# A change to a kernel

A Trainium2 kernel in raw Bass for eight cores. Each change is traced through the code before it is run; then its result is given, and at the end why.

## The inputs

From the reference program:

~~~python
kernel_name = 'mk_sandwich_d1_jaxref_1024_862c37'
def setup_inputs(seed: int = 0):
    np.random.seed(seed)
    _w = jnp.asarray
    def _L0_attn_setup():
        import jax, jax.numpy as jnp
        import numpy as np
        B, T = (4, 4096)
        D_MODEL, N_HEADS = (1024, 16)
        N_SINKS, WINDOW = (4, 512)
        D_HEAD = D_MODEL // N_HEADS
        key = jax.random.key(seed)
        k1, k2, k3, k4, k5 = jax.random.split(key, 5)
        s = D_MODEL ** (-0.5)
        x = jax.random.normal(k1, (B, T, D_MODEL), dtype=jnp.float32)
        Wq = jax.random.normal(k2, (D_MODEL, D_MODEL), dtype=jnp.float32) * s
        Wk = jax.random.normal(k3, (D_MODEL, D_MODEL), dtype=jnp.float32) * s
        Wv = jax.random.normal(k4, (D_MODEL, D_MODEL), dtype=jnp.float32) * s
        Wo = jax.random.normal(k5, (D_MODEL, D_MODEL), dtype=jnp.float32) * s
        return {'x': x, 'Wq': Wq, 'Wk': Wk, 'Wv': Wv, 'Wo': Wo}
    _L0_attn_in = _L0_attn_setup()
    def _L0_ffn_setup():
        import jax, jax.numpy as jnp
        import numpy as np
        def _bitlinear(x, w_latent):
            scale = jax.lax.stop_gradient(jnp.clip(jnp.mean(jnp.abs(w_latent), axis=1, keepdims=True), 1e-05, None))
            tern = jnp.clip(jnp.round(w_latent / scale), -1.0, 1.0)
            w = w_latent + jax.lax.stop_gradient(tern - w_latent)
            return x @ (w * scale).T
        key = jax.random.key(seed)
        ks = jax.random.split(key, 6)
        dim, hidden, rank = (1024, 4096, 16)
        B, S = (4, 4096)
        x = jax.random.normal(ks[0], (B, S, dim), dtype=jnp.float32)
        w_fc = 0.02 * jax.random.normal(ks[1], (hidden, dim), dtype=jnp.float32)
        w_proj = 0.02 * jax.random.normal(ks[2], (dim, hidden), dtype=jnp.float32)
        u = 0.02 * jax.random.normal(ks[3], (hidden, rank), dtype=jnp.float32)
        v = 0.02 * jax.random.normal(ks[4], (rank, dim), dtype=jnp.float32)
        fast_b = jax.random.normal(ks[5], (rank, rank), dtype=jnp.float32)
        gate = jnp.float32(0.05)
        return {'x': x, 'fast_b': fast_b, 'w_fc': w_fc, 'w_proj': w_proj, 'u': u, 'v': v, 'gate': gate}
    _L0_ffn_in = _L0_ffn_setup()
    _d = {
        "L0_attn_x": _L0_attn_in["x"],
        "L0_attn_Wq": _L0_attn_in["Wq"],
        "L0_attn_Wk": _L0_attn_in["Wk"],
        "L0_attn_Wv": _L0_attn_in["Wv"],
        "L0_attn_Wo": _L0_attn_in["Wo"],
        "L0_ffn_fast_b": _L0_ffn_in["fast_b"],
        "L0_ffn_w_fc": _L0_ffn_in["w_fc"],
        "L0_ffn_w_proj": _L0_ffn_in["w_proj"],
        "L0_ffn_u": _L0_ffn_in["u"],
        "L0_ffn_v": _L0_ffn_in["v"],
        "L0_ffn_gate": _L0_ffn_in["gate"],
    }
    _x0 = _d["L0_attn_x"]
    _d["L0_attn_x"] = jax.random.normal(jax.random.fold_in(jax.random.key(seed), 1), (2, 16384, 1024), dtype=_x0.dtype)
    del _x0
    return _d
~~~

## The kernel

This version passes the check below. Parts that the changes do not touch are left out, as marked.

~~~python
import numpy as np
from contextlib import ExitStack
import concourse.bass as bass
import concourse.mybir as mybir
from concourse.bass_utils import run_bass_kernel_spmd
F32 = mybir.dt.float32
BF16 = mybir.dt.bfloat16
FP8 = mybir.dt.float8e4
AF = mybir.ActivationFunctionType
ALU = mybir.AluOpType
AX = mybir.AxisListType
B, T, D = 2, 16384, 1024
HF, R = 4096, 16
NH, DH, SINKS, WIN, CTX = 16, 64, 4, 512, 516
# ... lines 15 to 19 left out
TOK = NIN + NACT
EPS = 1e-5
NEG = -1.0e9
TT = 512
NTILE = TOK // TT
NSUB = TT // 128
NI = TOK // 128
ROWB = TOK - 256
DCN = D // 128
HCN = HF // 128
# ... lines 30 to 63 left out
STEP_D = {4: 0, 7: 1, 9: 2, 11: 3}
# ... lines 65 to 74 stand in the diff
    t_mw = DI("mw", [128, CTX])
# ... lines 76 to 83 left out
    t_wpj = DI("wpj", [D, HF])
    t_u = DI("u", [128, NFU * R])
    t_v = DI("v", [R, D])
# ... lines 87 to 92 stand in the diff
        s_fc = sbuf("Sfc", [128, DCN * HF], BF16)
        s_pj = sbuf("Spj", [128, HCN * D], FP8)
        hsc2 = sbuf("hsc2", [128, NFU], F32)
        oscb = sbuf("oscb", [128, D], F32)
        cvec = sbuf("cvecs", [128, 8], F32)
        identb = sbuf("identb", [128, 128], BF16)
        identf = sbuf("identf", [128, 128], F32)
        r2 = sbuf("r2", [128, HCN * TT], BF16)
        xnT = sbuf("xnT", [128, DCN * TT], BF16)
# ... lines 102 to 109 stand in the diff
        lv2 = sbuf("lv2", [128, NI], F32)
        rs1 = sbuf("rs1", [128, NI], F32)
        rs2 = sbuf("rs2", [128, NI], F32)
# ... lines 113 to 135 left out
        with ExitStack() as actx:
# ... lines 137 to 139 left out
            QA = asb("QA", [128, 256], BF16)
            QB = asb("QB", [128, DCN * NH], BF16)
            KS = asb("KS", [128, DCN * SINKS], BF16)
            VS = asb("VS", [SINKS, D], BF16)
# ... lines 144 to 160 left out
            with ExitStack() as kctx:
                ksb = lambda n, s, dt: kctx.enter_context(
                    nc.sbuf_tensor(n, s, dt))
                KT = ksb("KT", [128, 2 * WIN], BF16)
# ... lines 165 to 169 left out
        fcb = [octx.enter_context(nc.psum_tensor(f"fcb{i}", [128, 512], F32))
               for i in range(3)]
        pjp = octx.enter_context(nc.psum_tensor("pjp", [128, 1024], F32))
        xp = octx.enter_context(nc.psum_tensor("xp", [128, 1024], F32))
        pt = octx.enter_context(nc.psum_tensor("pt", [128, 1024], BF16))
        pjb = [pjp[:, 0:512], pjp[:, 512:1024]]
# ... lines 176 to 192 left out
        yy = xy[2:4]
# ... lines 194 to 197 left out
        xA = ctxT[:, 2 * D:4 * D].bitcast(F32)
# ... lines 199 to 204 stand in the diff
            return xne[i - 6] if i in (6, 7) else xn[i % 2][:]
        def turn_bank(i):
            return (pt[:] if i < NSUB else
                    (pjb[0].bitcast(BF16), pjb[1].bitcast(BF16), pt[:],
                     xb[0])[i - NSUB])
        sem = lambda n: octx.enter_context(nc.semaphore(n))
# ... lines 211 to 219 left out
        d_xs = [sem("d_xs0"), sem("d_xs1")]
        d_xt = [sem("d_xt0"), sem("d_xt1")]
        d_xr = [sem("d_xr0"), sem("d_xr1")]
        d_out = [sem("d_out0"), sem("d_out1")]
# ... lines 224 to 246 left out
        a_osc = sem("a_osc")
# ... lines 248 to 272 left out
        p_fc = sem("p_fc")
        a_rl = sem("a_rl")
        v_r2 = sem("v_r2")
        a_r2 = sem("a_r2")
        p_pj = sem("p_pj")
        v_x1 = sem("v_x1")
        a_x1 = sem("a_x1")
        v_xn = sem("v_xn")
# ... lines 281 to 283 left out
        v_y = sem("v_y")
        v_st = sem("v_st")
        v_y2 = sem("v_y2")
        a_y2 = sem("a_y2")
# ... lines 288 to 293 stand in the diff
        @block.sync
        def _(sync):
# ... lines 296 to 308 left out
            def wload(n):
                if n < NFU:
                    src = t_wfc[n * 128:(n + 1) * 128, :]
                else:
                    q, k = divmod(n - NFU, 4)
                    src = t_wpj[q * 128:(q + 1) * 128, k * D:(k + 1) * D]
                sync.dma_start(stg[SLOT[n]][:], src).then_inc(
                    d_stg[SLOT[n]], 16)
            def load(dst, i, landed):
# ... lines 318 to 330 left out
            def turn(i):
                s = i % NSUB
                sync.dma_start_transpose(
                    xnT3[:, :, s * 128:s * 128 + 128], xn_of(i)
                ).then_inc(d_xt[i % 2], 16)
            def after_norm1(i):
                if i >= NI:
                    return
                sync.wait_ge(v_xn, i + 1)
                if i % NSUB == 0:
                    sync.wait_ge(p_fc, HCN * (i // NSUB))
                turn(i)
                if i + 2 < NI:
                    load(xs[i % 2], i + 2, d_xs[i % 2])
            def after_norm2(i):
                sync.wait_ge(v_out, i + 1)
                sync.dma_start(t_out[i * 128:(i + 1) * 128, :], yy[i % 2][:]
# ... lines 348 to 353 stand in the diff
                    h = 4 * q + STEP_D[s]
                    sync.wait_ge(v_pn, h + 1)
                    if h > 0:
                        sync.wait_ge(p_o, h)
                    else:
                        sync.wait_ge(v_pad, 1)
                    sync.dma_start_transpose(
                        PT[:].rearrange("p (c t) -> p c t", t=128), Pb[:]
                    ).then_inc(d_pt, 16)
# ... lines 363 to 378 left out
            for m in range(NUNIT):
# ... lines 380 to 389 left out
                if m == USERS[8][-1]:
                    load(xs[1], 9, d_xs[1])
                if m == USERS[1][-1]:
# ... lines 393 to 417 stand in the diff
                sync.dma_start(t_out[TOK - 128:TOK, cols], yy[1][:, cols]
                               ).then_inc(d_out[1], 16)
            sync.wait_ge(d_out[0], 16 * (NI // 2))
            sync.wait_ge(d_out[1], 16 * (NI // 2) + 16)
        @block.gpsimd
        def _(gp):
            def rows(g):
                if g > 1:
                    gp.wait_ge(v_lnr, g - 1)
                gp.dma_start(crow[g % 2][0:GROWS[g], :],
                             t_ctx[g * 128:g * 128 + GROWS[g], :]
                             ).then_inc(d_row[g % 2], 16)
# ... lines 430 to 435 stand in the diff
                inst.then_inc(g_own, 1)
                gp.wait_ge(g_own, own[0])
            def group(g):
                gp.wait_ge(a_abs, GRP * g + GRP)
# ... lines 440 to 458 left out
                else:
# ... lines 460 to 470 left out
                    gp.tensor_scalar(nthr[:, q:q + 1], thr[:, q:q + 1], -1.0,
                                     None, ALU.mult).then_inc(g_thr, 1)
            gp.dma_start(identb[:], t_id[:, :]).then_inc(d_cst, 16)
            gp.wait_ge(d_us, 16)
# ... lines 475 to 486 stand in the diff
            weights(1, piece(t_wq, 0))
            for q in range(4):
                gp.wait_ge(p_k, 2 * q + 2)
                weights(3 * q + 2, piece(t_wv, q))
                gp.wait_ge(p_q, q + 1)
# ... lines 492 to 508 left out
        def _(te):
            def turn(i):
                te.wait_ge(v_xn, i + 1)
                if 0 < i < NSUB:
                    te.wait_ge(a_xt, i)
                if i == NSUB:
                    te.wait_ge(v_lr, NFU)
                if i == 2:
                    te.wait_ge(a_ut, 1)
                for dc in range(DCN):
                    tr = te.transpose(turn_bank(i)[:, dc * 128:dc * 128 + 128],
                                      xn_of(i)[:, dc * 128:dc * 128 + 128],
                                      identb[:])
                tr.then_inc(p_xt, 1)
# ... lines 523 to 534 left out
            def fc(j, hc):
# ... lines 536 to 540 left out
                elif j == 1:
                    if hc > 2 and hc % 2 == 1:
                        te.wait_ge(a_rl, n - 2)
                    elif hc > 2:
                        te.wait_ge(v_r2, hc // 2 - 1)
                elif n - 3 >= 2 * HCN:
# ... lines 547 to 552 stand in the diff
                        bank,
                        s_fc[:, dci * HF + hc * 128:dci * HF + hc * 128 + 128],
                        xnT[:, dci * TT:(dci + 1) * TT],
                        start=(dci == 0), stop=(dci == DCN - 1))
                mm.then_inc(p_fc, 1)
            def proj_part(i, half, lo, hi, dst):
                j, s = divmod(i, NSUB)
                for hc in range(lo, hi):
                    if s == 0 and half == 0 and j == 0:
                        te.wait_ge(a_r2, hc + 1)
# ... lines 563 to 570 stand in the diff
                                   hc * TT + s * 128 + 128],
                        spj_even[:, hc // 2, hc % 2,
# ... lines 573 to 575 left out
            def proj(i, half):
                n = 2 * i + half
                if i < NSUB:
                    if i > 1:
                        te.wait_ge(v_y, n - 3)
                    else:
                        te.wait_ge(a_rl, 2 * HCN)
                        te.wait_ge(v_r2, HCN // 2)
                    proj_part(i, 1, 0, HCN, pjb[i % 2]).then_inc(p_pj, 2)
# ... lines 585 to 590 stand in the diff
                if g > 0:
# ... lines 592 to 817 left out
            for n in range(NUNIT):
# ... lines 819 to 837 left out
                if n >= NFU + 16:
# ... lines 839 to 841 left out
                    mm = proj_part(m // 4, 0, m % 4 * 8, m % 4 * 8 + 8,
# ... lines 843 to 848 left out
            for j in range(NTILE):
                i = NSUB * j
                if j > 1:
                    rows_in(j)
                    for hc in range(HCN):
# ... lines 854 to 867 stand in the diff
            def settled(inst):
                own[0] += 1
                inst.then_inc(a_own, 1)
                sc.wait_ge(a_own, own[0])
# ... lines 872 to 875 left out
            def rstd1(i):
                sc.wait_ge(v_x1, i + 1)
                rstd(rs1[:, i:i + 1], lv1[:, i:i + 1],
                     mv1[:, 2 * i + 1:2 * i + 2]).then_inc(a_x1, 1)
            def rstd2(i):
                sc.wait_ge(v_y2, i + 1)
                rstd(rs2[:, i:i + 1], lv2[:, i:i + 1],
                     mv2[:, 2 * i + 1:2 * i + 2]).then_inc(a_y2, 1)
            def turned(i):
                s = i % NSUB
                sc.wait_ge(p_xt, i + 1)
                sc.activation(xnT3[:, :, s * 128:s * 128 + 128],
                              turn_bank(i).rearrange("p (c t) -> p c t",
                                                     t=128),
                              AF.Copy).then_inc(a_xt, 1)
            def relu(j, hc):
                n = HCN * j + hc
                if 1 < n < HCN + 2:
                    sc.wait_ge(a_r2, n - 1)
                elif HCN < n < 2 * HCN + 2 and hc % 2 == 0:
# ... lines 896 to 901 stand in the diff
                    sc.wait_ge(g_thr, hc // GRP + 1)
                sc.wait_ge(p_fc, n + 1)
                bank = late[hc % 3] if j == 1 else fcb[n % 3][:, 0:TT]
                scale = thr if j == 0 or (j == 1 and hc % 2 == 0) else hsc2
                sc.activation(rpp[n % 2][:], bank, AF.Relu,
                              scale=scale[:, hc:hc + 1]).then_inc(a_rl, 1)
            def square(j, hc):
# ... lines 909 to 920 left out
                sc.wait_ge(a_rl, HCN * j + hc + 1)
                sc.activation(squares(j)[:, hc * TT:(hc + 1) * TT],
                              rpp[hc % 2][:], AF.Square).then_inc(a_r2, 1)
            def second(hc):
# ... lines 925 to 930 stand in the diff
                              pt[:].rearrange("p (c t) -> p c t", t=128),
                              AF.Copy).then_inc(a_ev, 1)
            def abssum(n):
# ... lines 934 to 936 left out
                sc.activation(absd[:], stg[SLOT[n]][:], AF.Abs,
                              accum_out=wsum[:, n:n + 1],
                              saturate=False).then_inc(a_abs, 1)
# ... lines 940 to 1113 left out
                    ut_copy(n // GRP + 1)
# ... lines 1115 to 1143 stand in the diff
            settled(sc.activation(nmean[:, 1:2], nmean[:, 0:1], AF.Copy,
                                  scale=rs2[:, NI - 1:NI]))
            sc.activation(yy[1][:, 512:1024], yy[1][:, 512:1024], AF.Identity,
                          scale=rs2[:, NI - 1:NI],
                          bias=nmean[:, 1:2]).then_inc(a_half, 1)
# ... lines 1149 to 1154 stand in the diff
                ve.wait_ge(v_own, own[0])
# ... lines 1156 to 1183 left out
            def norm1(i):
                stats1(i)
                apply1(i)
            def scaled(i, half):
                n = 2 * i + half
                cols = slice(512 * half, 512 * half + 512)
                if half == 0 and i > 1:
                    ve.wait_ge(d_out[i % 2], 16 * (i // 2))
                if i < NSUB and half == 0:
                    src = held[i]
                    ve.wait_ge(p_early, i + 1)
                else:
                    src = pjb[i % 2] if i < NSUB else pjb[half]
                    ve.wait_ge(p_pj, n + 1)
# ... lines 1198 to 1210 stand in the diff
                                         mv2[:, 2 * i:2 * i + 1],
                                         rs2[:, i:i + 1],
                                         ALU.subtract, ALU.mult))
            def plus_x(i):
                ve.wait_ge(d_xr[i % 2], 16 * (i // 2 + 1)
                           + (16 if i == NI - 2 else 0))
                ve.tensor_tensor(yy[i % 2][:], yy[i % 2][:], xr[i % 2][:],
                                 ALU.add).then_inc(v_out, 1)
# ... lines 1219 to 1225 left out
            def last_rows(i):
# ... lines 1227 to 1235 left out
                for half in range(2):
                    cols = slice(512 * half, 512 * half + 512)
# ... lines 1238 to 1242 left out
            def square(j, hc):
                n = HCN * j + hc
                ve.wait_ge(a_rl, n + 1)
                if j == 1 and hc in (1, 29):
                    m = NFU if hc == 1 else NUNIT
                    for k in range(m - 3, m):
                        if k in BY_PE:
                            ve.wait_ge(p_un, EVAC[k])
                        else:
                            ve.wait_ge(d_tr[k % 3], TURN_AT[k])
                bank = late[hc % 3] if j == 1 else fcb[n % 3][:, 0:TT]
                ve.tensor_tensor(squares(j)[:, hc * TT:(hc + 1) * TT], bank,
                                 rpp[n % 2][:], ALU.mult).then_inc(v_r2, 1)
            def cut(n):
# ... lines 1257 to 1280 left out
                ve.scalar_tensor_tensor(dst, stg[SLOT[n]][:],
# ... lines 1282 to 1287 stand in the diff
                settled(ve.bn_stats(ast6[0:n, 6:12], src[:, 512:1024]))
                ve.bn_aggr(amv[0:n, 2 * g:2 * g + 2],
# ... lines 1290 to 1350 left out
            def attend_end(t):
                q, s = divmod(t - T_QUAD, QSTEPS)
                if 0 <= t < NG:
                    ln_end(t)
                elif 0 <= q < 4 and s in STEP_S:
                    weights_of(4 * q + STEP_S[s])
                elif t == T_NORM:
                    residual_end(0, yA, xA)
                elif t == T_NORM + 1:
                    residual_end(1, yB[:], xB)
            def attend(t):
                if 0 <= t < NG:
                    ln(t)
                elif T_QUAD <= t < T_LAST:
                    q, s = divmod(t - T_QUAD, QSTEPS)
                    if s in STEP_S:
                        scores(4 * q + STEP_S[s])
                elif t == T_LAST:
                    row_scores()
                elif t == T_NORM:
                    residual(0, yA)
                elif t == T_NORM + 1:
                    residual(1, yB[:])
# ... lines 1374 to 1395 left out
                    apply1(STATS[n])
# ... lines 1397 to 1451 stand in the diff
    x = np.ascontiguousarray(np.asarray(L0_attn_x, dtype=np.float32))
# ... lines 1453 to 1475 left out
    for core in range(8):
# ... lines 1477 to 1490 left out
        cs = np.arange(SINKS)[None, :]
# ... lines 1492 to 1504 left out
    for core in range(8):
# ... lines 1506 to 1513 left out
~~~

## The check

Each version is built for the chip and then run in the instruction-level simulator with its race detector on. The run must end, and the outputs must be finite and agree with the reference within bounds. A version can fail by a data race, a semaphore race, a deadlock, NaN or inf, wrong values, a read of memory that it has not written, or a refusal by the build. The simulator fills memory that was never written with NaN and refuses most reads of bytes that still belong to an earlier tile. The race detector takes semaphore waits and drains, with what follows from them, as order. Queue order serves between TensorE's matmuls and transposes, except in the row-tile case below; on another engine it does not order a compute instruction's write after an earlier compute instruction's read, whatever the distance. It also counts as data races, when nothing orders them, two engines on one PSUM bank and 32-partition quadrant, reads included; two matmuls from different row tiles of one tiling mode into one bank and quadrant; and two Pool instructions in which different Q7 cores both read or both write the same 16 partitions, the cores being counted from each operand's start partition. A wait on an engine's compute instruction covers its earlier compute instructions. Most reads of SBUF or PSUM bytes last written under another tensor's name are refused, padding included.

## Change 1, to the kernel above

~~~diff
--- before.py
+++ after.py
@@ -65,10 +65,28 @@
 STEP_O = {7: 0, 9: 1, 11: 2, 12: 3}
 def fc_step(j, hc):
     return 16 * (j - 2) + hc // 4 - 1
-def proj_step(j, s, half):
-    return 16 * (j - 2) + 7 + 2 * s + half
+def proj_step(j, k):
+    return 16 * (j - 2) + 7 + k
+NPROD = 7
+SUM_AD, ONLY_A, SUM_AB, DIF_BD, ONLY_D, SUM_CD, DIF_CA = range(NPROD)
+COMBOS = [(ALU.add, (0, 0), (1, 1)),
+          (ALU.subtract, (0, 1), (1, 1)),
+          (None, (1, 1), None),
+          (ALU.add, (1, 0), (1, 1)),
+          (ALU.subtract, (1, 0), (0, 0)),
+          (None, (0, 0), None),
+          (ALU.add, (0, 0), (0, 1))]
+STAGED = [(0, 1), (1, 1), (0, 2), (2, 1), (3, 1), (4, 1), (4, 2)]
+NSTAGE = 5
+NRING = 3
+STEP_AFTER = {1: 0, 3: 1, 4: 2, 6: 3, 8: 4, 10: 5, 11: 6, 13: 7}
+def product(j, p):
+    return NPROD * (j - 2) + p
+def groups_to(j, p, pr):
+    return 2 * product(j, p) + pr + 1
 def build_nc():
-    nc = bass.Bass("TRN2", target_bir_lowering=False)
+    nc = bass.Bass("TRN2", target_bir_lowering=False,
+                   dynamic_dma_scratch_size=8192)
     DI = lambda n, s: nc.dram_tensor(n, s, F32, kind="ExternalInput")
     t_x = DI("x", [TOK, D])
     t_ctx = DI("ctx", [CN, D])
@@ -87,6 +105,7 @@
     t_fbT = DI("fbT", [R, R])
     t_gate = DI("gate", [R, 1])
     t_xa = nc.dram_tensor("xa", [NACT, D], F32, kind="Internal")
+    t_bc = nc.dram_tensor("bc", [NPROD * 128, HF * 2], FP8, kind="Internal")
     t_out = nc.dram_tensor("out", [TOK, D], F32, kind="ExternalOutput")
     with ExitStack() as octx:
         sbuf = lambda n, s, dt: octx.enter_context(nc.sbuf_tensor(n, s, dt))
@@ -102,8 +121,9 @@
         xs = [sbuf(f"xs{i}", [128, D], F32) for i in range(2)]
         xn = [sbuf(f"xn{i}", [128, D], BF16) for i in range(2)]
         rpp = [sbuf(f"rpp{i}", [128, TT], F32) for i in range(2)]
+        c21 = [sbuf(f"c21{i}", [128, 512], F32) for i in range(2)]
         st6 = sbuf("st6", [128, 12], F32)
-        s2 = sbuf("s2", [128, 12], F32)
+        s2 = sbuf("s2", [128, 24], F32)
         mv1 = sbuf("mv1", [128, 2 * NI], F32)
         mv2 = sbuf("mv2", [128, 2 * NI], F32)
         lv1 = sbuf("lv1", [128, NI], F32)
@@ -199,6 +219,24 @@
         xB = wsl[0][0:1, :].bitcast(F32)
         spj_pair = s_pj[:].bitcast(BF16).rearrange("p (c o) -> p c o", o=D)
         spj_even = s_pj[:].rearrange("p (c o e) -> p c e o", o=D, e=2)
+        quarter = lambda ap: ap.rearrange("p (c o) -> p c o", o=512)
+        ring = [quarter(s_pj[:, k * 2 * HF:(k + 1) * 2 * HF])
+                for k in range(NRING)]
+        xsl = s_pj[:, NRING * 2 * HF:].bitcast(BF16).rearrange(
+            "p (c t) -> p c t", t=256)
+        stage = [quarter(xnT[:].bitcast(FP8))] + [
+            quarter(r2[:, k * HF:(k + 1) * HF].bitcast(FP8))
+            for k in range(4)]
+        r4 = r2[:].rearrange("p (c e t) -> p c e t", e=2, t=TT)
+        qa, qb = r4[:, :, 0, 0:256], r4[:, :, 1, 0:256]
+        qc, qd = r4[:, :, 0, 256:512], r4[:, :, 1, 256:512]
+        pair = lambda pr: slice(pr * 128, pr * 128 + 128)
+        low, high = slice(0, 512), slice(512, 1024)
+        t22 = rpp
+        sixth = pt[:].bitcast(F32)
+        pbank = [pjb[0], pjb[1], sixth, fcb[0][:], fcb[1][:], fcb[2][:],
+                 pjb[0], pjb[1], fcb[0][:], fcb[1][:], fcb[2][:], sixth,
+                 pjb[0], pjb[1]]
         def squares(j):
             return r2b if j == 1 else r2
         def xn_of(i):
@@ -288,6 +326,25 @@
         v_out = sem("v_out")
         v_nm = sem("v_nm")
         a_half = sem("a_half")
+        v_bc = sem("v_bc")
+        a_bc = sem("a_bc")
+        d_st = [sem(f"d_st{i}") for i in range(NSTAGE)]
+        d_ring = [sem(f"d_ring{i}") for i in range(NRING)]
+        v_xs = sem("v_xs")
+        v_xab = sem("v_xab")
+        v_bd = sem("v_bd")
+        v_xcd = sem("v_xcd")
+        v_ca = sem("v_ca")
+        p_pr = sem("p_pr")
+        a_m1 = sem("a_m1")
+        a_m3 = sem("a_m3")
+        a_m4 = sem("a_m4")
+        v_t11 = sem("v_t11")
+        v_t22 = sem("v_t22")
+        v_c12 = sem("v_c12")
+        v_c22 = sem("v_c22")
+        v_c21 = sem("v_c21")
+        v_y21 = sem("v_y21")
         v_own = sem("v_own")
         a_own = sem("a_own")
         block = octx.enter_context(nc.Block())
@@ -348,6 +405,19 @@
                                ).then_inc(d_out[i % 2], 16)
                 if i + 2 < NI:
                     load(xr[i % 2], i + 2, d_xr[i % 2])
+            def combined(j, p):
+                m = product(j, p)
+                if m >= NPROD * (NTILE - 2):
+                    return
+                if m < NPROD:
+                    sync.wait_ge(d_st[STAGED[m][0]], 16 * STAGED[m][1])
+                if m >= NRING:
+                    sync.wait_ge(p_pr, 2 * (m - NRING) + 2)
+                p = m % NPROD
+                sync.dma_start(s_pj[:, (m % NRING) * 2 * HF:
+                                    (m % NRING + 1) * 2 * HF],
+                               t_bc[p * 128:(p + 1) * 128, :]
+                               ).then_inc(d_ring[m % NRING], 16)
             def attend(t):
                 q, s = divmod(t - T_QUAD, QSTEPS)
                 if 0 <= q < 4 and s in STEP_D:
@@ -393,25 +463,45 @@
                     load(xr[1], 1, d_xr[1])
                 if m == USERS[0][-1]:
                     load(xr[0], 0, d_xr[0])
-            for j in range(NTILE):
+            for i in range(NSUB):
+                if i < 2:
+                    sync.wait_ge(v_xn, 2 * NSUB + i + 1)
+                    load(xs[i], 10 + i, d_xs[i])
+                after_norm2(i)
+            sync.wait_ge(p_fc, 2 * HCN)
+            sync.wait_ge(d_st[0], 32)
+            turn(8)
+            turn(9)
+            for s in range(NSUB):
+                if s < 3:
+                    after_norm2(NSUB + s)
+                if s < 2:
+                    after_norm1(10 + s)
+            for j in range(2, NTILE):
                 i = NSUB * j
-                if j > 1:
-                    attend(fc_step(j, 3))
-                if j > 0:
+                attend(fc_step(j, 3))
+                if j == 2:
                     after_norm2(i - 1)
-                if j > 1:
-                    for hc in range(7, HCN, 4):
-                        attend(fc_step(j, hc))
-                for s in range(NSUB):
-                    if j > 0 and s < 3:
-                        after_norm1(i + 4 + s)
-                        if s == 2:
-                            after_norm1(i + 7)
-                    if j > 1:
-                        attend(proj_step(j, s, 0))
-                        attend(proj_step(j, s, 1))
-                    if s < 3:
-                        after_norm2(i + s)
+                    sync.wait_ge(p_pj, 4 * NSUB)
+                    sync.wait_ge(v_bc, 5)
+                    sync.wait_ge(a_bc, 2)
+                    for p in range(NRING):
+                        combined(2, p)
+                else:
+                    after_norm2(i - 2)
+                    after_norm2(i - 1)
+                for hc in range(7, HCN, 4):
+                    attend(fc_step(j, hc))
+                for g in range(2 * NPROD):
+                    if g in (0, 1, 3, 6):
+                        after_norm1(i + 4 + (0, 1, 3, 6).index(g))
+                    if g % 2 == 1:
+                        combined(j, g // 2 + NRING)
+                    if g in STEP_AFTER:
+                        attend(proj_step(j, STEP_AFTER[g]))
+                    if g in (9, 10):
+                        after_norm2(i + g - 9)
+            after_norm2(NI - 2)
             for half in range(2):
                 cols = slice(512 * half, 512 * half + 512)
                 sync.wait_ge(v_out, NI + half)
@@ -430,6 +520,11 @@
             def weights(m, src):
                 gp.dma_start(wsl[m % 2][:], src).then_inc(d_wt[m % 2], 16)
             piece = lambda t, q: t[q * 128:(q + 1) * 128, :]
+            def combined(p):
+                k = STAGED[p][0]
+                src = (xnT[:] if k == 0 else r2[:, (k - 1) * HF:k * HF])
+                gp.dma_start(t_bc[p * 128:(p + 1) * 128, :],
+                             src.bitcast(FP8)).then_inc(d_st[k], 16)
             own = [0]
             def settled(inst):
                 own[0] += 1
@@ -475,12 +570,26 @@
             gp.wait_ge(d_cv, 16)
             for g in range((NFU + NPU) // GRP):
                 group(g)
+            gp.wait_ge(v_bc, 1)
+            combined(SUM_AD)
+            gp.wait_ge(a_bc, 1)
+            combined(SUM_AB)
+            gp.wait_ge(v_bc, 2)
+            combined(ONLY_A)
+            gp.wait_ge(a_bc, 2)
+            combined(SUM_CD)
+            gp.wait_ge(v_bc, 3)
+            combined(DIF_BD)
+            gp.wait_ge(v_bc, 4)
+            combined(ONLY_D)
             gp.wait_ge(p_pj, 4 * NSUB)
             rows(0)
             rows(1)
             gp.dma_start(mask[:], t_mw[:, :]).then_inc(d_msk, 16)
             gp.dma_start(msB[:], t_ms[:, :]).then_inc(d_msk, 16)
             weights(0, piece(t_wk, 0))
+            gp.wait_ge(v_bc, 5)
+            combined(DIF_CA)
             for g in range(2, NG):
                 rows(g)
             gp.wait_ge(v_lnr, NG)
@@ -547,6 +656,11 @@
                     te.wait_ge(v_r2, n - 2 - 3 * HCN // 2)
                 if j == 2 and hc < 3:
                     te.wait_ge((v_y, a_osc, v_y)[hc], (7, 2, 5)[hc])
+                elif j > 2 and hc < 3 and n % 3 < 2:
+                    te.wait_ge(a_m4, 2 * (j - 3) + n % 3 + 1)
+                    te.wait_ge(v_t11, 6 * (j - 3) + n % 3 + 5)
+                elif j > 2 and hc < 3:
+                    te.wait_ge(v_c21, 2 * (j - 3) + 1)
                 bank = late[hc % 3] if j == 1 else fcb[n % 3][:, 0:TT]
                 for dci in range(DCN):
                     mm = te.matmul(
@@ -563,8 +677,6 @@
                     elif s == 0 and half == 0 and j == 1:
                         te.wait_ge(a_r2, HCN + HCN // 2)
                         te.wait_ge(v_r2, HCN // 2)
-                    elif s == 0 and half == 0:
-                        te.wait_ge(v_r2, HCN * (j - 2) + HCN // 2 + hc + 1)
                     mm = te.matmul(
                         dst,
                         squares(j)[:, hc * TT + s * 128:
@@ -585,6 +697,42 @@
                     return
                 te.wait_ge(v_y, n - 1)
                 proj_part(i, half, 0, HCN, pjb[half]).then_inc(p_pj, 1)
+            def prod(j, p, pr):
+                m = product(j, p)
+                lhs = (xsl, qa, xsl, qb, qd, xsl, qc)[p]
+                if pr == 0:
+                    te.wait_ge(d_ring[m % NRING], 16 * (m // NRING + 1))
+                if p == SUM_AD:
+                    if j == 2:
+                        te.wait_ge(v_y, 4 * NSUB)
+                    else:
+                        te.wait_ge(v_c22, 2 * (j - 3) + pr + 1)
+                elif p == ONLY_A:
+                    if pr == 0 and j > 2:
+                        te.wait_ge(v_c21, 2 * (j - 3) + 2)
+                elif p == SUM_AB:
+                    te.wait_ge(v_xab, 2 * (j - 2) + pr + 1)
+                elif p == DIF_BD:
+                    te.wait_ge(v_bd, 2 * (j - 2) + pr + 1)
+                    te.wait_ge(a_m1, 2 * (j - 2) + pr + 1)
+                elif p == ONLY_D and pr == 0:
+                    te.wait_ge(a_m3, 2 * (j - 2) + 2)
+                    te.wait_ge(v_t22, 4 * (j - 2) + 2)
+                elif p == ONLY_D:
+                    te.wait_ge(v_t11, 6 * (j - 2) + 1)
+                elif p == SUM_CD:
+                    te.wait_ge(v_xcd, 2 * (j - 2) + pr + 1)
+                    te.wait_ge(v_t11, 6 * (j - 2) + 2)
+                else:
+                    te.wait_ge(v_ca, 2 * (j - 2) + pr + 1)
+                    te.wait_ge(v_t11, 6 * (j - 2) + pr + 3)
+                for c in range(HCN // 2):
+                    if p == SUM_AD and pr == 0 and c % 2 == 0:
+                        te.wait_ge(v_xs, 8 * (j - 2) + c // 2 + 1)
+                    mm = te.matmul(pbank[2 * p + pr], lhs[:, c, pair(pr)],
+                                   ring[m % NRING][:, c, :],
+                                   start=(c == 0), stop=(c == HCN // 2 - 1))
+                mm.then_inc(p_pr, 1)
             def ut(g):
                 te.wait_ge(g_us, g + 1)
                 te.wait_ge(a_xt, NSUB if g > 0 else 2)
@@ -854,14 +1002,14 @@
                         fc(j, hc)
                         if hc % 4 == 3:
                             attend(fc_step(j, hc))
-                for s in range(NSUB):
+                    for g in range(2 * NPROD):
+                        prod(j, *divmod(g, 2))
+                        if g in STEP_AFTER:
+                            attend(proj_step(j, STEP_AFTER[g]))
+                for s in range(NSUB if j < 2 else 0):
                     if j > 0:
                         proj(i + s, 0)
-                    if j > 1:
-                        attend(proj_step(j, s, 0))
                     proj(i + s, 1)
-                    if j > 1:
-                        attend(proj_step(j, s, 1))
         @block.scalar
         def _(sc):
             own = [0]
@@ -896,6 +1044,8 @@
                     sc.wait_ge(a_r2, n - hc // 2 if j == 1 else 3 * HCN // 2)
                 elif j == 1 and n > HCN:
                     sc.wait_ge(v_r2, hc // 2)
+                elif j > 2 and hc < 2:
+                    sc.wait_ge(v_c22, 2 * (j - 3) + hc + 1)
                 elif n > 2 * HCN:
                     sc.wait_ge(v_r2, n - 1 - 3 * HCN // 2)
                 if j == 0 and hc % GRP == 0:
@@ -925,6 +1075,39 @@
                 relu(1, hc)
                 if hc % 2 == 0:
                     square(1, hc)
+            def combine(p, blk):
+                _, (e, h), _ = COMBOS[p]
+                k, turns = STAGED[p]
+                if turns == 2:
+                    sc.wait_ge(d_st[k], 16)
+                if k > 0:
+                    sc.wait_ge(p_pj, 2 * NSUB)
+                cs = slice(4 * blk, 4 * blk + 4)
+                cp = sc.activation(stage[k][:, cs, :],
+                                   spj_even[:, cs, e,
+                                            h * 512:h * 512 + 512], AF.Copy,
+                                   saturate=False)
+                if blk == 3:
+                    cp.then_inc(a_bc, 1)
+            def first_part(j, pr):
+                i = NSUB * j + pr
+                if pr == 0:
+                    sc.wait_ge(v_r2, HCN * (j - 2) + HCN // 2 + HCN)
+                sc.wait_ge(d_out[i % 2], 16 * (i // 2))
+                sc.wait_ge(p_pr, groups_to(j, SUM_AD, pr))
+                sc.activation(yy[pr][:, low], pbank[pr], AF.Copy)
+                sc.activation(t22[pr][:], pbank[pr], AF.Copy
+                              ).then_inc(a_m1, 1)
+            def copy_12(j, pr):
+                sc.wait_ge(p_pr, groups_to(j, ONLY_A, pr))
+                sc.activation(yy[pr][:, high], pbank[2 * ONLY_A + pr],
+                              AF.Copy).then_inc(a_m3, 1)
+            def copy_21(j, pr):
+                if j > 2:
+                    sc.wait_ge(v_y21, 2 * (j - 3) + pr + 1)
+                sc.wait_ge(p_pr, groups_to(j, ONLY_D, pr))
+                sc.activation(c21[pr][:], pbank[2 * ONLY_D + pr],
+                              AF.Copy).then_inc(a_m4, 1)
             def evac(n):
                 sc.wait_ge(p_un, EVAC[n])
                 sc.activation(sfc3[:, :, n * 128:n * 128 + 128],
@@ -1115,29 +1298,51 @@
             out_scale(1)
             for hc in LATE:
                 second(hc)
-            for j in range(NTILE):
+            rstd1(8)
+            rstd2(0)
+            rstd1(9)
+            rstd2(1)
+            rstd2(2)
+            combine(SUM_AB, 0)
+            combine(SUM_AB, 1)
+            rstd2(3)
+            combine(SUM_AB, 2)
+            combine(SUM_AB, 3)
+            rstd2(4)
+            combine(SUM_CD, 0)
+            combine(SUM_CD, 1)
+            rstd1(10)
+            rstd2(5)
+            combine(SUM_CD, 2)
+            combine(SUM_CD, 3)
+            rstd1(11)
+            rstd2(6)
+            for j in range(2, NTILE):
                 i = NSUB * j
-                more = 0 < j < NTILE - 1
-                if j == 1:
-                    rstd2(i - 1)
-                if j > 1:
-                    for hc in range(HCN):
-                        relu(j, hc)
-                        if hc == 3:
-                            rstd2(i - 1)
-                        if hc % 4 == 3:
-                            attend(fc_step(j, hc))
-                for s in range(NSUB):
-                    if more and s < 3:
-                        rstd1(i + 4 + s)
-                        if s == 2:
-                            rstd1(i + 7)
-                    if j > 1:
-                        attend(proj_step(j, s, 0))
-                    if s < 3:
-                        rstd2(i + s)
-                    if j > 1:
-                        attend(proj_step(j, s, 1))
+                more = j < NTILE - 1
+                for hc in range(HCN):
+                    relu(j, hc)
+                    if hc == 3:
+                        rstd2(i - 1)
+                    if hc % 4 == 3:
+                        attend(fc_step(j, hc))
+                if more:
+                    rstd1(i + 4)
+                for g in range(2 * NPROD):
+                    if g < 2:
+                        first_part(j, g)
+                    elif g // 2 == ONLY_A:
+                        copy_12(j, g % 2)
+                    elif g // 2 == ONLY_D:
+                        copy_21(j, g % 2)
+                    if g in STEP_AFTER:
+                        attend(proj_step(j, STEP_AFTER[g]))
+                    if more and g in (1, 3, 6):
+                        rstd1(i + 5 + (1, 3, 6).index(g))
+                    if g in (8, 9):
+                        rstd2(i + g - 8)
+                    if g == 12:
+                        rstd2(i + 2)
             rstd2(NI - 1)
             sc.wait_ge(a_y2, NI)
             sc.wait_ge(v_nm, 1)
@@ -1149,6 +1354,7 @@
         @block.vector
         def _(ve):
             own = [0]
+            stats_made = [0]
             def settled(inst):
                 own[0] += 1
                 inst.then_inc(v_own, 1)
@@ -1198,13 +1404,20 @@
                 ve.tensor_tensor(yy[i % 2][:, cols], src, oscb[:, cols],
                                  ALU.mult).then_inc(v_y, 1)
                 ve.wait_ge(v_y, n + 1)
-                if half == 0 and i > 0:
-                    ve.wait_ge(v_y2, i)
-                ve.bn_stats(s2[:, 6 * half:6 * half + 6],
-                            yy[i % 2][:, cols]).then_inc(v_st, 1)
+                stat(i, half)
+            def stat(i, half):
+                if i > 1:
+                    ve.wait_ge(v_y2, i - 1)
+                at = 12 * (i % 2) + 6 * half
+                stats_made[0] += 1
+                ve.bn_stats(s2[:, at:at + 6],
+                            yy[i % 2][:, 512 * half:512 * half + 512]
+                            ).then_inc(v_st, 1)
             def stats2(i):
-                ve.wait_ge(v_st, 2 * i + 2)
-                ve.bn_aggr(mv2[:, 2 * i:2 * i + 2], s2[:]).then_inc(v_y2, 1)
+                ve.wait_ge(v_st, stats_made[0])
+                ve.bn_aggr(mv2[:, 2 * i:2 * i + 2],
+                           s2[:, 12 * (i % 2):12 * (i % 2) + 12]
+                           ).then_inc(v_y2, 1)
             def norm2(i):
                 ve.wait_ge(a_y2, i + 1)
                 settled(ve.tensor_scalar(yy[i % 2][:], yy[i % 2][:],
@@ -1282,6 +1495,113 @@
                                         thr[:, c:c + 1], below[n % 2][:],
                                         ALU.is_gt, ALU.subtract,
                                         saturate=sat).then_inc(v_ab, 1)
+            def combine(p, blk):
+                op, (e0, h0), (e1, h1) = COMBOS[p]
+                k, turns = STAGED[p]
+                if p == SUM_AD:
+                    ve.wait_ge(p_fc, 2 * HCN)
+                else:
+                    ve.wait_ge(p_pj, 2 * NSUB)
+                if turns == 2:
+                    ve.wait_ge(d_st[k], 16)
+                cs = slice(4 * blk, 4 * blk + 4)
+                made = ve.tensor_tensor(
+                    stage[k][:, cs, :],
+                    spj_even[:, cs, e0, h0 * 512:h0 * 512 + 512],
+                    spj_even[:, cs, e1, h1 * 512:h1 * 512 + 512], op,
+                    saturate=False)
+                if blk == (2 if p == DIF_CA else 3):
+                    made.then_inc(v_bc, 1)
+            def sum_ad(j, blk):
+                if j == 2 and blk == 0:
+                    ve.wait_ge(a_bc, 2)
+                    ve.wait_ge(p_pj, 4 * NSUB)
+                c = slice(2 * blk, 2 * blk + 2)
+                ve.wait_ge(v_r2, HCN * (j - 2) + HCN // 2 + 4 * blk + 4)
+                ve.tensor_tensor(xsl[:, c, :], qa[:, c, :], qd[:, c, :],
+                                 ALU.add).then_inc(v_xs, 1)
+            def sum_ab(j, pr):
+                t = pair(pr)
+                ve.wait_ge(p_pr, groups_to(j, SUM_AD, pr))
+                ve.tensor_tensor(xsl[:, :, t], qa[:, :, t], qb[:, :, t],
+                                 ALU.add).then_inc(v_xab, 1)
+            def dif_bd(j, pr):
+                t = pair(pr)
+                ve.tensor_tensor(qb[:, :, t], qb[:, :, t], qd[:, :, t],
+                                 ALU.subtract).then_inc(v_bd, 1)
+            def sum_cd(j, pr):
+                t = pair(pr)
+                ve.wait_ge(p_pr, groups_to(j, SUM_AB, pr))
+                ve.tensor_tensor(xsl[:, :, t], qc[:, :, t], qd[:, :, t],
+                                 ALU.add).then_inc(v_xcd, 1)
+            def dif_ca(j, pr):
+                t = pair(pr)
+                ve.tensor_tensor(qc[:, :, t], qc[:, :, t], qa[:, :, t],
+                                 ALU.subtract).then_inc(v_ca, 1)
+            def add_12(j, pr):
+                ve.wait_ge(a_m3, 2 * (j - 2) + pr + 1)
+                ve.wait_ge(p_pr, groups_to(j, SUM_AB, pr))
+                ve.tensor_tensor(yy[pr][:, high], yy[pr][:, high],
+                                 pbank[2 * SUM_AB + pr], ALU.add
+                                 ).then_inc(v_c12, 1)
+            def add_11(j, pr, p):
+                k = (SUM_AB, DIF_BD, ONLY_D).index(p)
+                if k == 0:
+                    ve.wait_ge(a_m1, 2 * (j - 2) + pr + 1)
+                else:
+                    ve.wait_ge(v_t11, 6 * (j - 2) + 2 * k + pr - 1)
+                if p == ONLY_D:
+                    ve.wait_ge(a_m4, 2 * (j - 2) + pr + 1)
+                ve.wait_ge(p_pr, groups_to(j, p, pr))
+                ve.tensor_tensor(yy[pr][:, low], yy[pr][:, low],
+                                 pbank[2 * p + pr],
+                                 ALU.subtract if k == 0 else ALU.add
+                                 ).then_inc(v_t11, 1)
+            def add_22(j, pr, p):
+                k = (ONLY_A, SUM_CD).index(p)
+                if k == 0:
+                    ve.wait_ge(a_m3, 2 * (j - 2) + pr + 1)
+                else:
+                    ve.wait_ge(v_t22, 4 * (j - 2) + pr + 1)
+                ve.wait_ge(p_pr, groups_to(j, p, pr))
+                ve.tensor_tensor(t22[pr][:], t22[pr][:], pbank[2 * p + pr],
+                                 ALU.add if k == 0 else ALU.subtract
+                                 ).then_inc(v_t22, 1)
+            def add_21(j, pr):
+                ve.wait_ge(a_m4, 2 * (j - 2) + pr + 1)
+                ve.tensor_tensor(c21[pr][:], c21[pr][:],
+                                 pbank[2 * SUM_CD + pr], ALU.add
+                                 ).then_inc(v_c21, 1)
+            def y12(j, pr):
+                ve.wait_ge(v_c12, 2 * (j - 2) + pr + 1)
+                settled(ve.tensor_tensor(yy[pr][:, high], yy[pr][:, high],
+                                         oscb[:, high], ALU.mult))
+                stat(NSUB * j + pr, 1)
+            def y11(j, pr):
+                ve.wait_ge(v_t11, 6 * (j - 2) + pr + 5)
+                settled(ve.tensor_tensor(yy[pr][:, low], yy[pr][:, low],
+                                         oscb[:, low], ALU.mult))
+                stat(NSUB * j + pr, 0)
+            def y22(j, pr):
+                i = NSUB * j + 2 + pr
+                ve.wait_ge(d_out[i % 2], 16 * (i // 2))
+                ve.wait_ge(v_t22, 4 * (j - 2) + pr + 3)
+                ve.wait_ge(p_pr, groups_to(j, DIF_CA, pr))
+                ve.tensor_tensor(yy[pr][:, high], t22[pr][:],
+                                 pbank[2 * DIF_CA + pr], ALU.add
+                                 ).then_inc(v_c22, 1)
+                ve.wait_ge(v_c22, 2 * (j - 2) + pr + 1)
+                settled(ve.tensor_tensor(yy[pr][:, high], yy[pr][:, high],
+                                         oscb[:, high], ALU.mult))
+                stat(i, 1)
+            def y21(j, pr):
+                i = NSUB * j + 2 + pr
+                ve.wait_ge(d_out[i % 2], 16 * (i // 2))
+                ve.wait_ge(v_c21, 2 * (j - 2) + pr + 1)
+                ve.tensor_tensor(yy[pr][:, low], c21[pr][:], oscb[:, low],
+                                 ALU.mult).then_inc(v_y21, 1)
+                ve.wait_ge(v_y21, 2 * (j - 2) + pr + 1)
+                stat(i, 0)
             def stats(g, src):
                 n = src.shape[0]
                 ve.bn_stats(ast6[0:n, 0:6], src[:, 0:512])
@@ -1397,55 +1717,116 @@
             for hc in LATE:
                 if hc % 2 == 1:
                     square(1, hc)
-            for j in range(NTILE):
+            ve.wait_ge(a_osc, 2)
+            for i in range(NSUB):
+                scaled(i, 0)
+                if i < 2:
+                    norm1(8 + i)
+                scaled(i, 1)
+                stats2(i)
+                if i < 2:
+                    combine(SUM_AD, 2 * i)
+                    combine(SUM_AD, 2 * i + 1)
+                norm2(i)
+                plus_x(i)
+            made = [(p, b) for p in (ONLY_A, DIF_BD, ONLY_D) for b in range(4)]
+            made.append((DIF_CA, 3))
+            for i in range(NSUB, 2 * NSUB):
+                scaled(i, 0)
+                for p, b in made[:2]:
+                    combine(p, b)
+                made = made[2:]
+                if i in (5, 6):
+                    norm1(5 + i)
+                if i < 2 * NSUB - 1:
+                    scaled(i, 1)
+                    stats2(i)
+                    for p, b in made[:2]:
+                        combine(p, b)
+                    made = made[2:]
+                    norm2(i)
+                    plus_x(i)
+            for j in range(2, NTILE):
                 i = NSUB * j
-                more = 0 < j < NTILE - 1
-                if j == 1:
-                    scaled(i - 1, 1)
-                    stats2(i - 1)
-                    norm2(i - 1)
-                    plus_x(i - 1)
-                if j > 1:
-                    for hc in range(HCN):
-                        square(j, hc)
-                        if hc % 4 == 0 and hc > 0:
-                            attend_end(fc_step(j, hc - 1))
-                        if hc == 1:
-                            scaled(i - 1, 1)
-                        elif hc == 2:
-                            stats2(i - 1)
-                        elif hc == 4:
-                            norm2(i - 1)
-                        elif hc == 5:
-                            plus_x(i - 1)
-                        if hc % 4 == 3:
-                            attend(fc_step(j, hc))
-                for s in range(NSUB):
-                    if j == 0 and s == 0:
-                        ve.wait_ge(a_osc, 2)
-                        scaled(0, 0)
-                    if more and s < 3:
-                        norm1(i + 4 + s)
-                        if s == 2:
-                            norm1(i + 7)
-                    if j > 0 or s > 0:
-                        scaled(i + s, 0)
-                    if j > 1 and s == 0:
-                        attend_end(fc_step(j, HCN - 1))
-                    if j > 1:
-                        attend(proj_step(j, s, 0))
-                        attend_end(proj_step(j, s, 0))
-                    if s < 3:
-                        scaled(i + s, 1)
-                        stats2(i + s)
-                    if j > 1:
-                        attend(proj_step(j, s, 1))
-                        attend_end(proj_step(j, s, 1))
-                    if s < 3:
-                        norm2(i + s)
-                        plus_x(i + s)
-            scaled(NI - 1, 1)
+                more = j < NTILE - 1
+                if j > 2:
+                    y22(j - 1, 1)
+                    attend(proj_step(j - 1, 7))
+                    y21(j - 1, 1)
+                for hc in range(HCN):
+                    if j == 2 and hc % 8 == 0:
+                        k, turns = 1 + hc // 8, 2 if hc == 24 else 1
+                        ve.wait_ge(d_st[k], 16 * turns)
+                    square(j, hc)
+                    if hc % 4 == 0 and hc > 0:
+                        attend_end(fc_step(j, hc - 1))
+                    if hc == 0 and j > 2:
+                        attend_end(proj_step(j - 1, 7))
+                        stats2(i - 1)
+                    elif hc == 0:
+                        scaled(i - 1, 1)
+                        stats2(i - 1)
+                    elif hc == 1 and j > 2:
+                        norm2(i - 2)
+                    elif hc == 2 and j > 2:
+                        plus_x(i - 2)
+                    elif hc == 4:
+                        norm2(i - 1)
+                    elif hc == 5:
+                        plus_x(i - 1)
+                    if j == 2 and hc in (1, 2, 3):
+                        combine(DIF_CA, hc - 1)
+                    if hc % 4 == 3:
+                        sum_ad(j, hc // 4)
+                        attend(fc_step(j, hc))
+                if more:
+                    norm1(i + 4)
+                attend_end(fc_step(j, HCN - 1))
+                for g in range(2 * NPROD):
+                    p, pr = divmod(g, 2)
+                    if p == SUM_AD:
+                        sum_ab(j, pr)
+                    elif p == ONLY_A:
+                        add_22(j, pr, p)
+                        if pr == 1:
+                            dif_bd(j, 0)
+                            dif_bd(j, 1)
+                    elif p == SUM_AB:
+                        add_12(j, pr)
+                        add_11(j, pr, p)
+                        sum_cd(j, pr)
+                    elif p == DIF_BD:
+                        add_11(j, pr, p)
+                        dif_ca(j, pr)
+                        y12(j, pr)
+                    elif p == ONLY_D:
+                        add_11(j, pr, p)
+                        y11(j, pr)
+                        stats2(i + pr)
+                        if pr == 1:
+                            norm2(i)
+                            plus_x(i)
+                    elif p == SUM_CD:
+                        add_22(j, pr, p)
+                        add_21(j, pr)
+                        if pr == 0:
+                            norm2(i + 1)
+                            plus_x(i + 1)
+                    elif pr == 0:
+                        y22(j, 0)
+                        y21(j, 0)
+                        stats2(i + 2)
+                    if g in STEP_AFTER and g < 13:
+                        attend(proj_step(j, STEP_AFTER[g]))
+                    if more and g in (1, 3, 6):
+                        norm1(i + 5 + (1, 3, 6).index(g))
+                    if g in STEP_AFTER and g < 13:
+                        attend_end(proj_step(j, STEP_AFTER[g]))
+            y22(NTILE - 1, 1)
+            y21(NTILE - 1, 1)
             stats2(NI - 1)
+            norm2(NI - 2)
+            plus_x(NI - 2)
             last_rows(NI - 1)
     return nc
 def _stage_inputs(L0_attn_x, Wq, Wk, Wv, Wo, fast_b, w_fc, w_proj, u, v, gate):
~~~

### Trace

1. The diff, in order.
- Constants: `proj_step(j, k)`, `COMBOS`, `STAGED`, a 3-slot ring, `STEP_AFTER`, `product`, `groups_to`; smaller DMA scratch.
- Memory: DRAM `t_bc` [896, 8192] FP8, `c21` x2, `s2` 24 wide; views `ring`, `xsl` in `s_pj`, `stage` in `xnT`/`r2`, `qa..qd` in `r2`, `t22 = rpp`, `pbank` over pjb, `pt`, fcb.
- 20 new semaphores.
- Sync: `combined` loads ring slots; main loop rewritten. Gpsimd: stages written to `t_bc`.
- TensorE: `fc` bank waits, `prod`, loop.
- Scalar: `combine`, `first_part`, `copy_12`, `copy_21`, loop.
- Vector: `stat`, `combine`, sums and differences, `add_*`, `y*`, loop.

2. Is the algebra right? Let B11=(0,0), B12=(0,1), B21=(1,0), B22=(1,1), and A = [qa qb; qc qd].
- The products are (a+d)(B11+B22), a(B12-B22), (a+b)B22, (b-d)(B21+B22), d(B21-B11), (c+d)B11, (c-a)(B11+B12): Strassen's seven.
- `add_11` gives M1-M5+M7+M4, C12 = M3+M5, `add_21` gives M4+M2, and `add_22`/`y22` give M1+M3-M2+M6. All four agree.

3. Do the shapes fit? `xnT` holds 8*512 bf16 = 8192 bytes = 16*512 FP8, and each `r2` quarter has 4096 bf16, the same size. The ring takes 3*8192 = 24576 of 32768 bytes of `s_pj`; `xsl` takes the last 8192 = 16*256 bf16. Each `pbank` entry is one bank of 512 fp32, `pt` included (1024 bf16). The space total cannot be formed from the printed lines; about 8.2 KB is added against 8 KB of scratch released at most.

4. Staging, first trips. Can a stage be overwritten before its DMA is done?
- Stage 0: SUM_AD waits `p_fc` 64; SUM_AB waits `d_st[0]` 16; `turn(8)` waits 32.
- Stage 4: SUM_CD, then DIF_CA after `d_st[4]` 16.
- `made` has 13 entries, consumed 4, 4, 4, 1, so DIF_CA block 3 (bytes 24576 up) is done before tile 2. Blocks 0 to 2 follow at hc 1 to 3, and the fifth `v_bc` comes at block 2.
- `square(2, 24)` waits `d_st[4]` 32, and gpsimd sends that after `v_bc` 5. No cycle appears: gpsimd's earlier `p_pj` 16 needs only `v_y` 14, made at i = 6.

5. Does `sum_ad` overwrite `s_pj` bytes still being read? It waits `a_bc` 2, `p_pj` 16 and `v_r2` 16+4*blk+4. At blk 0 that is 20, the square of hc 3, which follows the vector engine's block-3 reads. DIF_CA block 2, issued later, reads bytes 16384 to 24575, outside `xsl`. Ring loads wait `v_bc` 5. Closed by those waits.

6. PSUM. fcb0 gets ONLY_A pr 1 after the last squares (`v_xs` up to 8), then ONLY_D pr 0 after `a_m3` 2 and `v_t22` 2. fcb2 gets SUM_CD pr 0 after `v_t11` +2. Scalar and vector reads of one bank are separated: `add_22` waits `a_m3`, the ONLY_D `add_11` waits `a_m4`. The next tile's fc waits `a_m4`, `v_t11` or `v_c21` by n % 3; with j=3, n=96 this matches banks 0, 1, 2. No conflict found.

7. Order of scalar against vector at g=8 to 10: `copy_21`, then `stats2(i)` on vector, `rstd2(i)` on scalar, `norm2(i)` at g=9; `rstd2(i+1)` after `copy_21(1)`, `norm2(i+1)` at g=10. At the tile end, `rstd2(i-1)` at hc 3 precedes `norm2(i-1)` at hc 4. No deadlock in these lines.

8. Vector in-place writes: `sum_ab(j, pr)` reads `qb[:, :, t]`, and `dif_bd(j, pr)` writes the same bytes. What orders the write after the read?
- `sum_ab` increments `v_xab`, which only TensorE waits for, in the SUM_AB branch, issued after ONLY_A.
- Vector, g=0 to 3: `sum_ab(0)` (p_pr 1 of the tile), `sum_ab(1)` (p_pr 2), `add_22(0)` (a_m3 1, p_pr 3), `add_22(1)` (a_m3 2, p_pr 4), `dif_bd(0)`, `dif_bd(1)`.
- p_pr 4 is ONLY_A pr 1, ahead of TensorE's `v_xab` wait. `a_m3` comes from `copy_12`, whose wait is on p_pr. `dif_bd` has no wait.
- In middle tiles, `norm1(i + 5)` at g=1 closes it: scalar's `rstd1` waits `v_x1`, incremented after both `sum_ab`, and vector then needs the `a_x1` result (also through scalar order to `a_m3`).
- In the last tile `more` is False: neither `rstd1` nor `norm1` runs. Only `attend(proj_step(j, 0))` and `attend_end(proj_step(j, 0))` could add a wait. Their row schedule is partly hidden; however, the attention rows go into the last rows, which are normalised a tile earlier, so the attention work should be over and the calls empty.

9. The same question for `qc`: `sum_cd(j, 0)` at g=4 reads it, `dif_ca(j, 0)` at g=6 writes it.
- After `sum_cd(0)` vector waits a_m3, a_m1, p_pr of SUM_AB1, then for DIF_BD0 `v_t11` >= 6(j-2)+1 and p_pr.
- That `v_t11` value is the increment of `add_11(j, 0, SUM_AB)`, issued just before `sum_cd(0)`; it does not cover it. TensorE's DIF_BD waits `v_bd` (from g=3) and `a_m1`; `v_xcd` is awaited only at SUM_CD, two products later.
- pr 1 is closed by `settled` in `y12(j, 0)`. For pr 0 only attention waits at g=4 could help, and in the last tile those should be empty.

10. Is the vector queue enough? The check says queue order on engines other than TensorE does not order a write after an earlier read, whatever the distance. So steps 8 and 9 leave two unordered pairs. The pipeline hazard is in keeping with the Trainium skill's statement that VectorE's DRAIN is not a data-visibility fence, though that measurement concerns reads after writes.

11. Remaining places: `s2` halves alternate and `stat` waits `v_y2` i-1; `relu` reuses `t22` after `v_c22`; next-tile squares follow p_pr of DIF_CA pr 1 through `y22`, which also covers the `qa`/`qd` reads via `v_ca`. All are ordered.

12. Weighing: values, shapes and cross-engine waits hold. What remains is `qb` and `qc` overwritten in place by the vector engine after its own unawaited reads, in the last tile at the latest. The forecast is a data race; the residual doubt is the hidden attention steps that might place a wait there.

Verdict before the run: it fails with a data race (chance of passing: 27 in 100).

### Result

The version passed the check. It also gave the right result on a Trainium2 chip.

## Why change 1 passed

A near version failed with a data race:

~~~text
PsumBankConflict: PSUM bank conflict (core 0): DVE READ(pt) and the earlier Activation READ(pt) both use PSUM bank 7, partitions 0-31, and nothing orders them: the earlier instruction is Activation instruction #315 and engine DVE is only synchronized with Activation instructions through #314.
Prior Instruction I-7242 : ACT Activation out=[dt.float32@xy2_set+512:[[1024, 128], [1, 512]]] in=[dt.float32@pt_set:[[512, 128], [1, 512]], 0, 1, 0] func=ActivationFunctionType.Copy  update:S[a_m3]++1
[cut]
~~~

From that version to this one:

~~~diff
--- before.py
+++ after.py
@@ -1551,4 +1551,6 @@
                 else:
                     ve.wait_ge(v_t11, 6 * (j - 2) + 2 * k + pr - 1)
+                if p == ONLY_D:
+                    ve.wait_ge(a_m4, 2 * (j - 2) + pr + 1)
                 ve.wait_ge(p_pr, groups_to(j, p, pr))
                 ve.tensor_tensor(yy[pr][:, low], yy[pr][:, low],
@@ -1559,5 +1561,5 @@
                 k = (ONLY_A, SUM_CD).index(p)
                 if k == 0:
-                    ve.wait_ge(a_m1, 2 * (j - 2) + pr + 1)
+                    ve.wait_ge(a_m3, 2 * (j - 2) + pr + 1)
                 else:
                     ve.wait_ge(v_t22, 4 * (j - 2) + pr + 1)
@@ -1750,4 +1752,5 @@
                 if j > 2:
                     y22(j - 1, 1)
+                    attend(proj_step(j - 1, 7))
                     y21(j - 1, 1)
                 for hc in range(HCN):
@@ -1759,5 +1762,5 @@
                         attend_end(fc_step(j, hc - 1))
                     if hc == 0 and j > 2:
-                        attend(proj_step(j - 1, 7))
+                        attend_end(proj_step(j - 1, 7))
                         stats2(i - 1)
                     elif hc == 0:
@@ -1765,5 +1768,4 @@
                         stats2(i - 1)
                     elif hc == 1 and j > 2:
-                        attend_end(proj_step(j - 1, 7))
                         norm2(i - 2)
                     elif hc == 2 and j > 2:
~~~

The easiest break was a PSUM bank read by two engines. `pbank[2 * ONLY_A]` is `sixth`, a view of `pt`. `copy_12(j, 0)` reads it on ScalarE and `add_22(j, 0, ONLY_A)` on VectorE. Both wait for the same `p_pr` count, which orders them after the matmul but not against each other. The check counts read against read, and the Trainium skill's PSUM page lists ScalarE-read with VectorE-read among measured collisions.

The near version made `add_22` wait for `a_m1`, which `first_part` increments before `copy_12`. Its message names exactly this: a DVE read of `pt`, and instruction #315, the copy with `update:S[a_m3]++1`, while DVE was synchronized only through #314. `ve.wait_ge(a_m3, 2 * (j - 2) + pr + 1)` closes it: at j=2, pr=0 the value is 1, that copy's own increment.

The added `ve.wait_ge(a_m4, 2 * (j - 2) + pr + 1)` does the same between `copy_21` and the ONLY_D `add_11` on fcb0 and fcb1. The third edit, moving `attend` and `attend_end`, likely does not bear on this message.

The same-engine overwrites of `qb` and `qc` drew no report. For `qb` in the last tile and for `qc` at pr 0, no printed line was found that awaits those reads, so why they are accepted is less certain than the PSUM account.

The trace in hindsight. Steps 8 to 10 went wrong as a forecast. "The same question for `qc`" and the `qb` pair were turned into a reported race, with the attention steps assumed empty in the last tile. The passing run refutes the report. The counts themselves recheck: `v_t11` + 1 precedes `sum_cd(j, 0)`, and `dif_bd` has no wait.

Step 10 rested on the check's rule; the measured hazard that it added concerns a read after a write, as it said itself. The same Trainium skill page says that the next op does not start until the pipe empties, with an exception for ops that are not held. That does not prove order.

Step 1 miscounts the semaphores: the diff adds 19 names, and with five `d_st` and three `d_ring` that is 25, not 20. Step 3 is also wrong. `c21` is two tiles of 512 fp32, 4096 bytes, and `s2` grows by 48, so 4144 bytes are added, not about 8.2 KB; the scratch falls from 16 KiB to 8192 bytes.

Step 6 did close the near version's fault, through `a_m3` and `a_m4`.

To carry over. When a change lets ScalarE copy a PSUM bank that VectorE also reads, check that the later reader's waits cover that copy, as a wait for its own semaphore does here, and not only the matmul or an earlier copy.
